# A change to a kernel

A Trainium2 kernel in raw Bass. Each change is traced through the code before it is run; then its result is given, and at the end why.

## The inputs

From the reference program:

~~~python
kernel_name = 'mk_cond_resid_d1_seqx_r4_355262'
_drawn_inputs = setup_inputs
def setup_inputs(seed: int=0):
    np.random.seed(seed)
    _w = jnp.asarray
    def _rec_inputs():
        import jax
        import jax.numpy as jnp
        _rk = jax.random.key(seed)
        x = -0.000125 + 0.9999 * jax.random.normal(jax.random.fold_in(_rk, 1), (8, 512, 256), jnp.float32)
        _lenS = 512 - jax.random.randint(jax.random.fold_in(_rk, 7), (8,), 0, max(1, 512 // 4) + 1, jnp.int32)
        _lenS2 = 512 - jax.random.randint(jax.random.fold_in(_rk, 8), (8,), 0, max(1, 512 // 4) + 1, jnp.int32)
        cond_1024 = -0.00493535 + 1.00056 * jax.random.normal(jax.random.fold_in(_rk, 11), (8, 256), jnp.float32)
        return (x, cond_1024)
    x, cond_1024 = _rec_inputs()
    def _L0_cond_setup():
        import jax, jax.numpy as jnp
        import numpy as np
        import math
        N, T, D, H = (64, 128, 256, 256)
        def lstm_forward(x, h0, Wx, Wh, b):
            Hd = h0.shape[1]
            xW = jnp.einsum('ntd,dg->ntg', x, Wx) + b
            c0 = jnp.zeros_like(h0)
            def step(carry, xw_t):
                prev_h, prev_c = carry
                a = xw_t + prev_h @ Wh
                i = jax.nn.sigmoid(a[:, :Hd])
                f = jax.nn.sigmoid(a[:, Hd:2 * Hd])
                o = jax.nn.sigmoid(a[:, 2 * Hd:3 * Hd])
                g = jnp.tanh(a[:, 3 * Hd:])
                next_c = f * prev_c + i * g
                next_h = o * jnp.tanh(next_c)
                return ((next_h, next_c), next_h)
            (_, _), hs = jax.lax.scan(step, (h0, c0), jnp.swapaxes(xW, 0, 1))
            return jnp.swapaxes(hs, 0, 1)
        key = jax.random.key(seed)
        k1, k2, k3, k4 = jax.random.split(key, 4)
        x = jax.random.normal(k1, (N, T, D), dtype=jnp.float32)
        h0 = jax.random.normal(k2, (N, H), dtype=jnp.float32)
        Wx = jax.random.normal(k3, (D, 4 * H), dtype=jnp.float32) / math.sqrt(D)
        Wh = jax.random.normal(k4, (H, 4 * H), dtype=jnp.float32) / math.sqrt(H)
        b = jnp.zeros((4 * H,), dtype=jnp.float32)
        return {'x': x, 'h0': h0, 'Wx': Wx, 'Wh': Wh, 'b': b}
    _L0_cond_all = _L0_cond_setup()
    _L0_cond_in = {k: v for k, v in _L0_cond_all.items() if k in ('Wx', 'Wh', 'b')}
    del _L0_cond_all
    return {'x': x, 'cond_1024': cond_1024, 'L0_cond_Wx': _L0_cond_in['Wx'], 'L0_cond_Wh': _L0_cond_in['Wh'], 'L0_cond_b': _L0_cond_in['b']}
def setup_inputs(seed=0):
    import zlib
    import numpy as np
    out = dict(_drawn_inputs(seed))
    spreads = {'L0_cond_b': (0.0, 0.1)}
    factors = {}
    for name, (base, spread) in spreads.items():
        noise = np.random.default_rng([zlib.crc32(name.encode()), seed]).standard_normal(out[name].shape)
        drawn = base * np.exp(spread * noise) if base else spread * noise
        out[name] = jnp.asarray(drawn.astype(out[name].dtype))
    for name, factor in factors.items():
        out[name] = (out[name] * factor).astype(out[name].dtype)
    return out
~~~

## The kernel

This version passes the check below.

~~~python
import concourse.bass as bass
from concourse import mybir
from contextlib import ExitStack
def lstm_residual(nc, x, h0, Wx, Wh, b, out):
    fp32 = mybir.dt.float32
    bf16 = mybir.dt.bfloat16
    ALU = mybir.AluOpType
    ACT = mybir.ActivationFunctionType
    AX = mybir.AxisListType
    N, T, D = x.shape
    HID = h0.shape[1]
    P = 128
    KD = D // P
    C = HID // P
    G = 4
    REF_GATE = [3, 1, 0, 2]
    PARTS = 3
    TS = 16
    COLS = TS * N
    HALVES = 2
    STEPS = TS * HALVES
    TURNS = T // STEPS
    GROUPS = T // TS
    TILES = C * G
    PIECES = 2
    PS = TS // PIECES
    LOADS = G * PARTS
    EARLY = 7
    ctx = ExitStack()
    with ctx:
        def sb(name, shape, dt=fp32):
            return ctx.enter_context(nc.sbuf_tensor(name, shape, dt))
        def ps(name, shape, dt=fp32):
            return ctx.enter_context(nc.psum_tensor(name, shape, dt))
        def sem(name):
            return ctx.enter_context(nc.semaphore(name))
        wx = sb("wx", [P, KD, G * HID])
        wh = sb("wh", [P, C, G * HID])
        wh_rest = sb("wh_rest", [P, C, G * HID])
        wh_part = [sb(f"wh_part{p}", [P, C, G * HID], bf16) for p in range(PARTS)]
        bias_raw = sb("bias_raw", [P, TILES])
        bias = sb("bias", [P, TILES])
        ident = sb("ident", [P, P])
        ident_bf = sb("ident_bf", [P, P], bf16)
        x_rows = [sb(f"x_rows{h}", [COLS, D]) for h in range(HALVES)]
        xT = [sb(f"xT{h}", [P, KD, COLS]) for h in range(HALVES)]
        XZ = [sb(f"XZ{h}", [P, PARTS * TILES * COLS]) for h in range(HALVES)]
        h0_rows = sb("h0_rows", [N, HID])
        H = [sb(f"H{h}", [P, C * PARTS * COLS]) for h in range(HALVES)]
        H0 = sb("H_init", [P, C * PARTS * N])
        halves = sb("halves", [P, C, PS * N])
        h_half = [sb(f"h_half{p}", [P, C, PS * N]) for p in range(PIECES)]
        yT = sb("yT", [P, C, COLS])
        y_rows = sb("y_rows", [COLS, D])
        X = [[sb(f"X{p}{c}", [P, 1 + G, N]) for c in range(C)] for p in range(2)]
        FI = [sb(f"FI{c}", [P, 2, N]) for c in range(C)]
        Z = [[ps(f"Z{p}{c}", [P, 512]) for c in range(C)] for p in range(2)]
        XP = [ps(f"XP{p}", [P, 512]) for p in range(2)]
        xT_ps = ps("xT_ps", [P, 512])
        y_ps = ps("y_ps", [P, 512])
        SUMS = slice(PARTS * G * N, (PARTS + 1) * G * N)
        TANH_C = slice(SUMS.stop, SUMS.stop + N)
        wx_in = sem("wx_in")
        wh_in = sem("wh_in")
        bias_in = sem("bias_in")
        h0_in = sem("h0_in")
        x_in = [sem(f"x_in{h}") for h in range(HALVES)]
        consts_made = sem("consts_made")
        ident_bf_made = sem("ident_bf_made")
        bias_made = sem("bias_made")
        wh_split = sem("wh_split")
        h0_T = sem("h0_T")
        h0_copied = sem("h0_copied")
        H0_split = sem("H0_split")
        xT_made = sem("xT_made")
        xT_copied = sem("xT_copied")
        xp_made = sem("xp_made")
        xp_copied = sem("xp_copied")
        xz_rest = sem("xz_rest")
        z_done = [sem(f"z_done{c}") for c in range(C)]
        summed = [sem(f"summed{c}") for c in range(C)]
        gates_done = [sem(f"gates_done{c}") for c in range(C)]
        fi_done = [sem(f"fi_done{c}") for c in range(C)]
        S_done = [sem(f"S_done{c}") for c in range(C)]
        tanh_done = [sem(f"tanh_done{c}") for c in range(C)]
        H_done = [sem(f"H_done{c}") for c in range(C)]
        rest_done = [sem(f"rest_done{c}") for c in range(C)]
        state_done = [sem(f"state_done{c}") for c in range(C)]
        half_done = sem("half_done")
        yT_done = sem("yT_done")
        y_made = sem("y_made")
        y_copied = sem("y_copied")
        y_out = sem("y_out")
        H_val = [t[:, :].rearrange("q (c p t n) -> q c p t n", c=C, p=PARTS, t=TS) for t in H]
        H_up = [t[:, :].bitcast(bf16).rearrange("q (c p t n u) -> q c p t n u", c=C, p=PARTS, t=TS, u=2) for t in H]
        H0_val = H0[:, :].rearrange("q (p c n) -> q p c n", c=C, p=PARTS)
        H0_up = H0[:, :].bitcast(bf16).rearrange("q (p c n u) -> q p c n u", c=C, p=PARTS, u=2)
        XZ_val = [t[:, :].rearrange("q (p j t) -> q p j t", p=PARTS, j=TILES) for t in XZ]
        XZ_up = [t[:, :].bitcast(bf16).rearrange("q (p j t u) -> q p j t u", p=PARTS, j=TILES, u=2) for t in XZ]
        def gate_w(w, k, g, c):
            at = REF_GATE[g] * HID + c * P
            return w[:, k, at:at + P]
        MMS = TILES * KD
        def proj_step(m):
            return 1 + m * 12 // MMS
        block = ctx.enter_context(nc.Block())
        def turns(eng, body):
            body(0, True, False)
            with eng.Fori(1, TURNS - 1) as i:
                body(i, False, False)
            body(TURNS - 1, False, True)
        @block.sync
        def _(sp):
            def load_x(i, half):
                t0 = i * STEPS + half * TS
                src = x[:, bass.ds(t0, TS), :].rearrange("n t d -> t n d")
                sp.dma_start(x_rows[half][:, :], src).then_inc(x_in[half], 16)
            def store_y(t0):
                dst = out[:, bass.ds(t0, TS), :].rearrange("n t d -> t n d")
                sp.dma_start(dst, y_rows[:, :]).then_inc(y_out, 16)
            sp.dma_start(h0_rows[:, :], h0).then_inc(h0_in, 16)
            load_x(0, 0)
            sp.dma_start(wx[:, :, :], Wx.rearrange("(k p) n -> p k n", p=P)).then_inc(wx_in, 16)
            for g in range(G):
                for c in range(C):
                    at = REF_GATE[g] * HID + c * P
                    j = c * G + g
                    sp.dma_start(bias_raw[:, j:j + 1], b[at:at + P].rearrange("(p a) -> p a", a=1)).then_inc(bias_in, 16)
            load_x(0, 1)
            def body(i, first, last):
                for half in range(HALVES):
                    g = i * HALVES + half
                    if not last:
                        sp.wait_ge(xT_made, g + 1)
                        load_x(i + 1, half)
                    if not (first and half == 0):
                        sp.wait_ge(y_copied, g)
                        store_y(i * STEPS + half * TS - TS)
            turns(sp, body)
            sp.wait_ge(y_copied, GROUPS)
            store_y(T - TS)
            sp.wait_ge(y_out, 16 * GROUPS)
        @block.gpsimd
        def _(pool):
            nc.gpsimd.memset(ident[:, :], 0.0).then_inc(consts_made, 1)
            nc.gpsimd.memset(halves[:, :, :], 0.5).then_inc(consts_made, 1)
            pool.wait_ge(consts_made, 2)
            nc.gpsimd.affine_select(out=ident[:, :], in_=ident[:, :], compare_op=ALU.not_equal, fill=1.0, base=0,
                                    pattern=[[-1, P]], channel_multiplier=1).then_inc(consts_made, 1)
            def split_xz(g, half, j0, j1):
                lot = j0 // (j1 - j0)
                lots = TILES // (j1 - j0)
                pool.wait_ge(xp_copied, g * TILES + j1)
                for p in range(1, PARTS):
                    if p > 1:
                        pool.wait_ge(xz_rest, (g * lots + lot) * (PARTS - 1) + p - 1)
                    nc.gpsimd.tensor_tensor(XZ_val[half][:, p, j0:j1, :], XZ_val[half][:, p - 1, j0:j1, :],
                                            XZ_up[half][:, p - 1, j0:j1, :, 1], ALU.subtract).then_inc(xz_rest, 1)
            def residual(g, half, piece):
                done = g * TS + (piece + 1) * PS
                for c in range(C):
                    pool.wait_ge(H_done[c], done)
                if not (isinstance(g, int) and g == 0):
                    pool.wait_ge(y_made, g)
                pool.wait_ge(xT_copied, g + 1)
                s0, s1 = piece * PS, (piece + 1) * PS
                nc.gpsimd.tensor_tensor(h_half[piece][:, :, :], H_val[half][:, :, 0, s0:s1, :].rearrange("q c t n -> q c (t n)"),
                                        halves[:, :, :], ALU.mult).then_inc(half_done, 1)
                pool.wait_ge(half_done, g * PIECES + piece + 1)
                nc.gpsimd.tensor_tensor(yT[:, :, s0 * N:s1 * N], h_half[piece][:, :, :], xT[half][:, :, s0 * N:s1 * N],
                                        ALU.add).then_inc(yT_done, 1)
            for j in range(0, TILES, 2):
                split_xz(0, 0, j, j + 2)
            def body(i, first, last):
                for half in range(HALVES):
                    g = i * HALVES + half
                    more = not (last and half == 1)
                    if not (first and half == 0):
                        residual(g - 1, 1 - half, 1)
                    for j in range(0, TILES // 2, 2):
                        if more:
                            split_xz(g + 1, 1 - half, j, j + 2)
                    residual(g, half, 0)
                    for j in range(TILES // 2, TILES, 2):
                        if more:
                            split_xz(g + 1, 1 - half, j, j + 2)
            turns(pool, body)
            residual(GROUPS - 1, 1, 1)
        @block.scalar
        def _(act):
            act.dma_start(wh[:, :, :], Wh.rearrange("(k p) n -> p k n", p=P)).then_inc(wh_in, 16)
            def copy_xT(g, half):
                act.wait_ge(xT_made, g + 1)
                if not isinstance(g, int) or g >= 2:
                    act.wait_ge(yT_done, (g - 1) * PIECES)
                nc.scalar.activation(xT[half][:, :, :].rearrange("p k c -> p (k c)"), xT_ps[:, 0:KD * COLS],
                                     ACT.Copy).then_inc(xT_copied, 1)
            def copy_xp(g, half, j):
                act.wait_ge(xp_made, g * TILES + j + 1)
                nc.scalar.activation(XZ_val[half][:, 0, j, :], XP[j % 2][:, 0:COLS], ACT.Identity,
                                     bias=bias[:, j:j + 1], scale=1.0 if j % G == 0 else 0.5).then_inc(xp_copied, 1)
            def copy_y(g):
                act.wait_ge(y_made, g + 1)
                if not (isinstance(g, int) and g == 0):
                    act.wait_ge(y_out, 16 * g)
                nc.scalar.activation(y_rows[:, :], y_ps[:, 0:D], ACT.Copy).then_inc(y_copied, 1)
            act.wait_ge(h0_T, 1)
            nc.scalar.activation(H0[:, 0:C * N], y_ps[:, 0:C * N], ACT.Copy, scale=2.0).then_inc(h0_copied, 1)
            copy_xT(0, 0)
            act.wait_ge(bias_made, 2)
            for j in range(TILES):
                copy_xp(0, 0, j)
            def step(t, s):
                par = s % 2
                for c in range(C):
                    act.wait_ge(summed[c], t + 1)
                    nc.scalar.activation(X[par][c][:, 1:1 + G, :].rearrange("q g n -> q (g n)"),
                                         Z[par][c][:, SUMS],
                                         ACT.Tanh).then_inc(gates_done[c], 1)
                for c in range(C):
                    act.wait_ge(S_done[c], t + 2)
                    nc.scalar.activation(Z[par][c][:, TANH_C], X[1 - par][c][:, 0, :], ACT.Tanh,
                                         scale=0.5).then_inc(tanh_done[c], 1)
            def body(i, first, last):
                for half in range(HALVES):
                    g = i * HALVES + half
                    more = not (last and half == 1)
                    for s in range(TS):
                        step(i * STEPS + half * TS + s, s)
                        if s == 0 and more:
                            copy_xT(g + 1, 1 - half)
                        if s == 2 and not (first and half == 0):
                            copy_y(g - 1)
                        for j in range(TILES):
                            if more and proj_step(KD * j + KD - 1) + 1 == s:
                                copy_xp(g + 1, 1 - half, j)
            turns(act, body)
            copy_y(GROUPS - 1)
        @block.vector
        def _(dve):
            for c in range(C):
                nc.vector.memset(X[0][c][:, 0, :], 0.0).then_inc(S_done[c], 1)
            dve.wait_ge(consts_made, 3)
            nc.vector.tensor_copy(ident_bf[:, :], ident[:, :]).then_inc(ident_bf_made, 1)
            dve.wait_ge(bias_in, 16 * TILES)
            nc.vector.tensor_scalar(bias[:, :], bias_raw[:, :], 0.5, None, ALU.mult).then_inc(bias_made, 1)
            dve.wait_ge(bias_made, 1)
            nc.vector.tensor_copy(bias[:, 0:TILES:G], bias_raw[:, 0:TILES:G]).then_inc(bias_made, 1)
            dve.wait_ge(wh_in, 16)
            sig = slice(0, 3 * HID)
            tan = slice(3 * HID, 4 * HID)
            nc.vector.tensor_scalar(wh[:, :, sig], wh[:, :, sig], 0.25, None, ALU.mult).then_inc(wh_split, 1)
            nc.vector.tensor_scalar(wh[:, :, tan], wh[:, :, tan], 0.5, None, ALU.mult).then_inc(wh_split, 1)
            dve.wait_ge(wh_split, 2)
            nc.vector.tensor_copy(wh_part[0][:, :, :], wh[:, :, :]).then_inc(wh_split, 1)
            dve.wait_ge(wh_split, 3)
            nc.vector.tensor_tensor(wh_rest[:, :, :], wh[:, :, :], wh_part[0][:, :, :],
                                    ALU.subtract).then_inc(wh_split, 1)
            dve.wait_ge(wh_split, 4)
            nc.vector.tensor_copy(wh_part[1][:, :, :], wh_rest[:, :, :]).then_inc(wh_split, 1)
            dve.wait_ge(wh_split, 5)
            nc.vector.tensor_tensor(wh_part[2][:, :, :], wh_rest[:, :, :], wh_part[1][:, :, :],
                                    ALU.subtract).then_inc(wh_split, 1)
            dve.wait_ge(h0_copied, 1)
            for p in range(1, PARTS):
                if p > 1:
                    dve.wait_ge(H0_split, p - 1)
                nc.vector.tensor_tensor(H0_val[:, p, :, :], H0_val[:, p - 1, :, :], H0_up[:, p - 1, :, :, 1],
                                        ALU.subtract).then_inc(H0_split, 1)
            def add_parts(t, s, c):
                z = Z[s % 2][c]
                dve.wait_ge(z_done[c], t + 1)
                nc.vector.tensor_reduce(z[:, SUMS],
                                        z[:, 0:PARTS * G * N].rearrange("q (p m) -> q m p", p=PARTS),
                                        axis=AX.X, op=ALU.add).then_inc(summed[c], 1)
            def products(t, s, c):
                now = X[s % 2][c]
                dve.wait_ge(gates_done[c], t + 1)
                nc.vector.scalar_tensor_tensor(out=FI[c][:, :, :], in0=now[:, 2:4, :], scalar=1.0,
                                               in1=now[:, 0:2, :], op0=ALU.add, op1=ALU.mult).then_inc(fi_done[c], 1)
            def cell(t, s, c):
                dve.wait_ge(fi_done[c], t + 1)
                nc.vector.scalar_tensor_tensor(out=X[1 - s % 2][c][:, 0, :], in0=FI[c][:, 0, :], scalar=0.5,
                                               in1=FI[c][:, 1, :], op0=ALU.mult, op1=ALU.add).then_inc(S_done[c], 1)
            def state(t, half, s, c):
                dve.wait_ge(tanh_done[c], t + 1)
                nc.vector.scalar_tensor_tensor(out=H_val[half][:, c, 0, s, :], in0=X[s % 2][c][:, 4, :], scalar=1.0,
                                               in1=Z[s % 2][c][:, TANH_C], op0=ALU.add, op1=ALU.mult).then_inc(H_done[c], 1)
            def rest(t, half, s, c, p, before, after):
                dve.wait_ge(before, t + 1)
                nc.vector.tensor_tensor(H_val[half][:, c, p + 1, s, :], H_val[half][:, c, p, s, :],
                                        H_up[half][:, c, p, s, :, 1], ALU.subtract).then_inc(after, 1)
            def step(t, half, s):
                add_parts(t, s, 0)
                products(t, s, 0)
                add_parts(t, s, 1)
                cell(t, s, 0)
                products(t, s, 1)
                state(t, half, s, 0)
                cell(t, s, 1)
                rest(t, half, s, 0, 0, H_done[0], rest_done[0])
                rest(t, half, s, 0, 1, rest_done[0], state_done[0])
                state(t, half, s, 1)
                rest(t, half, s, 1, 0, H_done[1], rest_done[1])
                rest(t, half, s, 1, 1, rest_done[1], state_done[1])
            def body(i, first, last):
                for half in range(HALVES):
                    if not first:
                        dve.wait_ge(half_done, (i * HALVES + half - 1) * PIECES)
                    for s in range(TS):
                        step(i * STEPS + half * TS + s, half, s)
            turns(dve, body)
        @block.tensor
        def _(pe):
            def transpose_x(g, half, i):
                pe.wait_ge(x_in[half], 16 * (i + 1))
                if not (isinstance(g, int) and g == 0):
                    pe.wait_ge(xT_copied, g)
                for k in range(KD):
                    last = nc.tensor.transpose(xT_ps[:, k * COLS:(k + 1) * COLS], x_rows[half][:, k * P:(k + 1) * P],
                                               ident[:, :])
                last.then_inc(xT_made, 1)
            def project(g, half, m):
                j, k = divmod(m, KD)
                if m == 0:
                    pe.wait_ge(xT_copied, g + 1)
                if k == 0 and not (isinstance(g, int) and g == 0 and j < 2):
                    pe.wait_ge(xp_copied, g * TILES + j - 1)
                mm = nc.tensor.matmul(XP[j % 2][:, 0:COLS], gate_w(wx, k, j % G, j // G), xT[half][:, k, :],
                                      start=k == 0, stop=k == KD - 1)
                if k == KD - 1:
                    mm.then_inc(xp_made, 1)
            def transpose_y(g):
                pe.wait_ge(yT_done, (g + 1) * PIECES)
                if not (isinstance(g, int) and g == 0):
                    pe.wait_ge(y_copied, g)
                for c in range(C):
                    last = nc.tensor.transpose(y_ps[:, c * P:(c + 1) * P], yT[:, c, :], ident[:, :])
                last.then_inc(y_made, 1)
            def open_step(g, half, s):
                if s == 0:
                    pe.wait_ge(xz_rest, (g + 1) * (TILES // 2) * (PARTS - 1))
                for c in range(C):
                    nc.tensor.matmul(Z[s % 2][c][:, 0:PARTS * G * N], ident_bf[:, :],
                                     XZ_up[half][:, :, c * G:(c + 1) * G, s * N:(s + 1) * N, 1],
                                     start=True, stop=False, skip_group_check=True)
            def recur(s, k, c, first, end, moving, last_k):
                z = Z[s % 2][c][:, 0:PARTS * G * N].rearrange("q (p g n) -> q p g n", p=PARTS, g=G)
                for n in range(first, end):
                    g, part = divmod(n, PARTS)
                    mm = nc.tensor.matmul(z[:, :, g, :], gate_w(wh_part[part], k, g, c), moving, start=False,
                                          stop=last_k, skip_group_check=True)
                if last_k:
                    mm.then_inc(z_done[c], 1)
            pe.wait_ge(consts_made, 3)
            pe.wait_ge(h0_in, 16)
            for c in range(C):
                mm = nc.tensor.transpose(y_ps[:, c * N:(c + 1) * N], h0_rows[:, c * P:(c + 1) * P], ident[0:N, 0:N])
            mm.then_inc(h0_T, 1)
            transpose_x(0, 0, 0)
            pe.wait_ge(wx_in, 16)
            for m in range(MMS):
                project(0, 0, m)
            pe.wait_ge(ident_bf_made, 1)
            open_step(0, 0, 0)
            pe.wait_ge(wh_split, 6)
            def body(i, first, last):
                for half in range(HALVES):
                    g = i * HALVES + half
                    more = not (last and half == 1)
                    for s in range(TS):
                        t = i * STEPS + half * TS + s
                        start = first and half == 0 and s == 0
                        if start:
                            moving = [H0_up[:, :, k, :, 1] for k in range(C)]
                        elif s == 0:
                            moving = [H_up[1 - half][:, k, :, TS - 1, :, 1] for k in range(C)]
                        else:
                            moving = [H_up[half][:, k, :, s - 1, :, 1] for k in range(C)]
                        if start:
                            pe.wait_ge(H0_split, PARTS - 1)
                        else:
                            pe.wait_ge(state_done[0], t)
                        recur(s, 0, 0, 0, LOADS, moving[0], False)
                        recur(s, 0, 1, 0, EARLY, moving[0], False)
                        if not start:
                            pe.wait_ge(state_done[1], t)
                        recur(s, 1, 0, 0, LOADS, moving[1], True)
                        recur(s, 0, 1, EARLY, LOADS, moving[0], False)
                        recur(s, 1, 1, 0, LOADS, moving[1], True)
                        if s < TS - 1:
                            open_step(g, half, s + 1)
                        elif more:
                            open_step(g + 1, 1 - half, 0)
                        if s == 0 and more:
                            transpose_x(g + 1, 1 - half, i + half)
                        if s == 1 and not (first and half == 0):
                            transpose_y(g - 1)
                        for m in range(MMS):
                            if more and proj_step(m) == s:
                                project(g + 1, 1 - half, m)
            turns(pe, body)
            transpose_y(GROUPS - 1)
_INS = ["x", "cond_1024", "L0_cond_Wx", "L0_cond_Wh", "L0_cond_b"]
_OUT = ((8, 512, 256), "float32")
def kernel(**inputs):
    import numpy as _np
    import concourse.bacc as _bacc
    from concourse import mybir as _mybir
    from concourse.bass_utils import run_bass_kernel_spmd as _run
    nc = _bacc.Bacc("TRN2", target_bir_lowering=False, num_devices=1)
    arrays, args = {}, []
    for name in _INS:
        a = _np.ascontiguousarray(inputs[name])
        arrays[f"in_{name}"] = a
        args.append(nc.dram_tensor(f"in_{name}", a.shape, _mybir.dt.from_np(a.dtype), kind="ExternalInput").ap())
    args.append(nc.dram_tensor("out_0", _OUT[0], _mybir.dt.from_np(_np.dtype(_OUT[1])), kind="ExternalOutput").ap())
    lstm_residual(nc, *args)
    r = _run(nc, [arrays], core_ids=[0])
    return r.results[0]["out_0"]
~~~

## The check

Each version is built for the chip and then run in the instruction-level simulator with its race detector on. The run must end, and the outputs must be finite and agree with the reference within bounds. A version can fail by a data race, a semaphore race, a deadlock, NaN or inf, wrong values, a read of memory that it has not written, or a refusal by the build. The simulator fills memory that was never written with NaN and refuses most reads of bytes that still belong to an earlier tile.

## Change 1, to the kernel above

~~~diff
--- before.py
+++ after.py
@@ -24,8 +24,9 @@
     TILES = C * G
     PIECES = 2
     PS = TS // PIECES
-    LOADS = G * PARTS
-    EARLY = 7
+    FIRST = G - 1
+    LOADS = FIRST * PARTS
+    EARLY = 5
     ctx = ExitStack()
     with ctx:
         def sb(name, shape, dt=fp32):
@@ -54,12 +55,15 @@
         y_rows = sb("y_rows", [COLS, D])
         X = [[sb(f"X{p}{c}", [P, 1 + G, N]) for c in range(C)] for p in range(2)]
         FI = [sb(f"FI{c}", [P, 2, N]) for c in range(C)]
+        o_sum = [sb(f"o_sum{c}", [P, N]) for c in range(C)]
         Z = [[ps(f"Z{p}{c}", [P, 512]) for c in range(C)] for p in range(2)]
-        XP = [ps(f"XP{p}", [P, 512]) for p in range(2)]
-        xT_ps = ps("xT_ps", [P, 512])
-        y_ps = ps("y_ps", [P, 512])
-        SUMS = slice(PARTS * G * N, (PARTS + 1) * G * N)
+        ZO = [ps(f"ZO{c}", [P, 512]) for c in range(C)]
+        XP = ps("XP", [P, 512])
+        T_ps = ps("T_ps", [P, 512])
+        ZCOLS = slice(0, PARTS * FIRST * N)
+        SUMS = slice(ZCOLS.stop, ZCOLS.stop + FIRST * N)
         TANH_C = slice(SUMS.stop, SUMS.stop + N)
+        OCOLS = slice(0, PARTS * N)
         wx_in = sem("wx_in")
         wh_in = sem("wh_in")
         bias_in = sem("bias_in")
@@ -78,6 +82,9 @@
         xp_copied = sem("xp_copied")
         xz_rest = sem("xz_rest")
         z_done = [sem(f"z_done{c}") for c in range(C)]
+        o_done = [sem(f"o_done{c}") for c in range(C)]
+        o_summed = [sem(f"o_summed{c}") for c in range(C)]
+        o_tanh = [sem(f"o_tanh{c}") for c in range(C)]
         summed = [sem(f"summed{c}") for c in range(C)]
         gates_done = [sem(f"gates_done{c}") for c in range(C)]
         fi_done = [sem(f"fi_done{c}") for c in range(C)]
@@ -100,9 +107,7 @@
         def gate_w(w, k, g, c):
             at = REF_GATE[g] * HID + c * P
             return w[:, k, at:at + P]
-        MMS = TILES * KD
-        def proj_step(m):
-            return 1 + m * 12 // MMS
+        PROJ = 2
         block = ctx.enter_context(nc.Block())
         def turns(eng, body):
             body(0, True, False)
@@ -193,19 +198,19 @@
                 act.wait_ge(xT_made, g + 1)
                 if not isinstance(g, int) or g >= 2:
                     act.wait_ge(yT_done, (g - 1) * PIECES)
-                nc.scalar.activation(xT[half][:, :, :].rearrange("p k c -> p (k c)"), xT_ps[:, 0:KD * COLS],
+                nc.scalar.activation(xT[half][:, :, :].rearrange("p k c -> p (k c)"), T_ps[:, 0:KD * COLS],
                                      ACT.Copy).then_inc(xT_copied, 1)
             def copy_xp(g, half, j):
                 act.wait_ge(xp_made, g * TILES + j + 1)
-                nc.scalar.activation(XZ_val[half][:, 0, j, :], XP[j % 2][:, 0:COLS], ACT.Identity,
+                nc.scalar.activation(XZ_val[half][:, 0, j, :], XP[:, 0:COLS], ACT.Identity,
                                      bias=bias[:, j:j + 1], scale=1.0 if j % G == 0 else 0.5).then_inc(xp_copied, 1)
             def copy_y(g):
                 act.wait_ge(y_made, g + 1)
                 if not (isinstance(g, int) and g == 0):
                     act.wait_ge(y_out, 16 * g)
-                nc.scalar.activation(y_rows[:, :], y_ps[:, 0:D], ACT.Copy).then_inc(y_copied, 1)
+                nc.scalar.activation(y_rows[:, :], T_ps[:, 0:D], ACT.Copy).then_inc(y_copied, 1)
             act.wait_ge(h0_T, 1)
-            nc.scalar.activation(H0[:, 0:C * N], y_ps[:, 0:C * N], ACT.Copy, scale=2.0).then_inc(h0_copied, 1)
+            nc.scalar.activation(H0[:, 0:C * N], T_ps[:, 0:C * N], ACT.Copy, scale=2.0).then_inc(h0_copied, 1)
             copy_xT(0, 0)
             act.wait_ge(bias_made, 2)
             for j in range(TILES):
@@ -214,10 +219,12 @@
                 par = s % 2
                 for c in range(C):
                     act.wait_ge(summed[c], t + 1)
-                    nc.scalar.activation(X[par][c][:, 1:1 + G, :].rearrange("q g n -> q (g n)"),
+                    nc.scalar.activation(X[par][c][:, 1:G, :].rearrange("q g n -> q (g n)"),
                                          Z[par][c][:, SUMS],
                                          ACT.Tanh).then_inc(gates_done[c], 1)
                 for c in range(C):
+                    act.wait_ge(o_summed[c], t + 1)
+                    nc.scalar.activation(X[par][c][:, G, :], o_sum[c][:, :], ACT.Tanh).then_inc(o_tanh[c], 1)
                     act.wait_ge(S_done[c], t + 2)
                     nc.scalar.activation(Z[par][c][:, TANH_C], X[1 - par][c][:, 0, :], ACT.Tanh,
                                          scale=0.5).then_inc(tanh_done[c], 1)
@@ -232,7 +239,7 @@
                         if s == 2 and not (first and half == 0):
                             copy_y(g - 1)
                         for j in range(TILES):
-                            if more and proj_step(KD * j + KD - 1) + 1 == s:
+                            if more and s == PROJ + j:
                                 copy_xp(g + 1, 1 - half, j)
             turns(act, body)
             copy_y(GROUPS - 1)
@@ -270,9 +277,12 @@
             def add_parts(t, s, c):
                 z = Z[s % 2][c]
                 dve.wait_ge(z_done[c], t + 1)
-                nc.vector.tensor_reduce(z[:, SUMS],
-                                        z[:, 0:PARTS * G * N].rearrange("q (p m) -> q m p", p=PARTS),
+                nc.vector.tensor_reduce(z[:, SUMS], z[:, ZCOLS].rearrange("q (p m) -> q m p", p=PARTS),
                                         axis=AX.X, op=ALU.add).then_inc(summed[c], 1)
+            def add_o_parts(t, c):
+                dve.wait_ge(o_done[c], t + 1)
+                nc.vector.tensor_reduce(o_sum[c][:, :], ZO[c][:, OCOLS].rearrange("q (p m) -> q m p", p=PARTS),
+                                        axis=AX.X, op=ALU.add).then_inc(o_summed[c], 1)
             def products(t, s, c):
                 now = X[s % 2][c]
                 dve.wait_ge(gates_done[c], t + 1)
@@ -283,6 +293,7 @@
                 nc.vector.scalar_tensor_tensor(out=X[1 - s % 2][c][:, 0, :], in0=FI[c][:, 0, :], scalar=0.5,
                                                in1=FI[c][:, 1, :], op0=ALU.mult, op1=ALU.add).then_inc(S_done[c], 1)
             def state(t, half, s, c):
+                dve.wait_ge(o_tanh[c], t + 1)
                 dve.wait_ge(tanh_done[c], t + 1)
                 nc.vector.scalar_tensor_tensor(out=H_val[half][:, c, 0, s, :], in0=X[s % 2][c][:, 4, :], scalar=1.0,
                                                in1=Z[s % 2][c][:, TANH_C], op0=ALU.add, op1=ALU.mult).then_inc(H_done[c], 1)
@@ -292,15 +303,17 @@
                                         H_up[half][:, c, p, s, :, 1], ALU.subtract).then_inc(after, 1)
             def step(t, half, s):
                 add_parts(t, s, 0)
+                add_parts(t, s, 1)
                 products(t, s, 0)
-                add_parts(t, s, 1)
+                add_o_parts(t, 0)
                 cell(t, s, 0)
                 products(t, s, 1)
+                add_o_parts(t, 1)
+                cell(t, s, 1)
                 state(t, half, s, 0)
-                cell(t, s, 1)
                 rest(t, half, s, 0, 0, H_done[0], rest_done[0])
+                state(t, half, s, 1)
                 rest(t, half, s, 0, 1, rest_done[0], state_done[0])
-                state(t, half, s, 1)
                 rest(t, half, s, 1, 0, H_done[1], rest_done[1])
                 rest(t, half, s, 1, 1, rest_done[1], state_done[1])
             def body(i, first, last):
@@ -316,53 +329,71 @@
                 pe.wait_ge(x_in[half], 16 * (i + 1))
                 if not (isinstance(g, int) and g == 0):
                     pe.wait_ge(xT_copied, g)
+                    if not isinstance(g, int) or g > 2:
+                        pe.wait_ge(y_copied, g - 2)
                 for k in range(KD):
-                    last = nc.tensor.transpose(xT_ps[:, k * COLS:(k + 1) * COLS], x_rows[half][:, k * P:(k + 1) * P],
+                    last = nc.tensor.transpose(T_ps[:, k * COLS:(k + 1) * COLS], x_rows[half][:, k * P:(k + 1) * P],
                                                ident[:, :])
                 last.then_inc(xT_made, 1)
-            def project(g, half, m):
-                j, k = divmod(m, KD)
-                if m == 0:
+            def project(g, half, j):
+                if j == 0:
                     pe.wait_ge(xT_copied, g + 1)
-                if k == 0 and not (isinstance(g, int) and g == 0 and j < 2):
-                    pe.wait_ge(xp_copied, g * TILES + j - 1)
-                mm = nc.tensor.matmul(XP[j % 2][:, 0:COLS], gate_w(wx, k, j % G, j // G), xT[half][:, k, :],
-                                      start=k == 0, stop=k == KD - 1)
-                if k == KD - 1:
-                    mm.then_inc(xp_made, 1)
-            def transpose_y(g):
+                if not (isinstance(g, int) and g == 0 and j == 0):
+                    pe.wait_ge(xp_copied, g * TILES + j)
+                for k in range(KD):
+                    mm = nc.tensor.matmul(XP[:, 0:COLS], gate_w(wx, k, j % G, j // G), xT[half][:, k, :],
+                                          start=k == 0, stop=k == KD - 1)
+                mm.then_inc(xp_made, 1)
+            def transpose_y(g, with_x=True):
                 pe.wait_ge(yT_done, (g + 1) * PIECES)
                 if not (isinstance(g, int) and g == 0):
                     pe.wait_ge(y_copied, g)
-                for c in range(C):
-                    last = nc.tensor.transpose(y_ps[:, c * P:(c + 1) * P], yT[:, c, :], ident[:, :])
+                pe.wait_ge(xT_copied, g + 3 if with_x else GROUPS)
+                for c in range(C):
+                    last = nc.tensor.transpose(T_ps[:, c * P:(c + 1) * P], yT[:, c, :], ident[:, :])
                 last.then_inc(y_made, 1)
             def open_step(g, half, s):
                 if s == 0:
                     pe.wait_ge(xz_rest, (g + 1) * (TILES // 2) * (PARTS - 1))
                 for c in range(C):
-                    nc.tensor.matmul(Z[s % 2][c][:, 0:PARTS * G * N], ident_bf[:, :],
-                                     XZ_up[half][:, :, c * G:(c + 1) * G, s * N:(s + 1) * N, 1],
+                    nc.tensor.matmul(Z[s % 2][c][:, ZCOLS], ident_bf[:, :],
+                                     XZ_up[half][:, :, c * G:c * G + FIRST, s * N:(s + 1) * N, 1],
+                                     start=True, stop=False, skip_group_check=True)
+            def open_o(t, half, s, any_before):
+                for c in range(C):
+                    if any_before:
+                        pe.wait_ge(o_summed[c], t)
+                    nc.tensor.matmul(ZO[c][:, OCOLS], ident_bf[:, :],
+                                     XZ_up[half][:, :, c * G + FIRST, s * N:(s + 1) * N, 1],
                                      start=True, stop=False, skip_group_check=True)
             def recur(s, k, c, first, end, moving, last_k):
-                z = Z[s % 2][c][:, 0:PARTS * G * N].rearrange("q (p g n) -> q p g n", p=PARTS, g=G)
+                z = Z[s % 2][c][:, ZCOLS].rearrange("q (p g n) -> q p g n", p=PARTS, g=FIRST)
                 for n in range(first, end):
                     g, part = divmod(n, PARTS)
                     mm = nc.tensor.matmul(z[:, :, g, :], gate_w(wh_part[part], k, g, c), moving, start=False,
                                           stop=last_k, skip_group_check=True)
                 if last_k:
                     mm.then_inc(z_done[c], 1)
+            def recur_o(c, moving):
+                z = ZO[c][:, OCOLS].rearrange("q (p n) -> q p n", p=PARTS)
+                for k in range(C):
+                    for part in wh_part:
+                        mm = nc.tensor.matmul(z, gate_w(part, k, FIRST, c), moving[k], start=False,
+                                              stop=k == C - 1, skip_group_check=True)
+                mm.then_inc(o_done[c], 1)
             pe.wait_ge(consts_made, 3)
             pe.wait_ge(h0_in, 16)
             for c in range(C):
-                mm = nc.tensor.transpose(y_ps[:, c * N:(c + 1) * N], h0_rows[:, c * P:(c + 1) * P], ident[0:N, 0:N])
+                mm = nc.tensor.transpose(T_ps[:, c * N:(c + 1) * N], h0_rows[:, c * P:(c + 1) * P], ident[0:N, 0:N])
             mm.then_inc(h0_T, 1)
+            pe.wait_ge(h0_copied, 1)
             transpose_x(0, 0, 0)
             pe.wait_ge(wx_in, 16)
-            for m in range(MMS):
-                project(0, 0, m)
+            for j in range(TILES):
+                project(0, 0, j)
             pe.wait_ge(ident_bf_made, 1)
             open_step(0, 0, 0)
+            open_o(0, 0, 0, False)
             pe.wait_ge(wh_split, 6)
             def body(i, first, last):
                 for half in range(HALVES):
@@ -388,6 +419,8 @@
                         recur(s, 1, 0, 0, LOADS, moving[1], True)
                         recur(s, 0, 1, EARLY, LOADS, moving[0], False)
                         recur(s, 1, 1, 0, LOADS, moving[1], True)
+                        for c in range(C):
+                            recur_o(c, moving)
                         if s < TS - 1:
                             open_step(g, half, s + 1)
                         elif more:
@@ -395,12 +428,16 @@
                         if s == 0 and more:
                             transpose_x(g + 1, 1 - half, i + half)
                         if s == 1 and not (first and half == 0):
-                            transpose_y(g - 1)
-                        for m in range(MMS):
-                            if more and proj_step(m) == s:
-                                project(g + 1, 1 - half, m)
+                            transpose_y(g - 1, more)
+                        for j in range(TILES):
+                            if more and s == PROJ + j:
+                                project(g + 1, 1 - half, j)
+                        if s < TS - 1:
+                            open_o(t + 1, half, s + 1, True)
+                        elif more:
+                            open_o(t + 1, 1 - half, 0, True)
             turns(pe, body)
-            transpose_y(GROUPS - 1)
+            transpose_y(GROUPS - 1, False)
 _INS = ["x", "cond_1024", "L0_cond_Wx", "L0_cond_Wh", "L0_cond_b"]
 _OUT = ((8, 512, 256), "float32")
 def kernel(**inputs):
~~~

### Trace

1. The diff, hunk by hunk.
- Constants: FIRST=3, LOADS=9, EARLY=5.
- Memory: new SBUF `o_sum[c]` [128,8]. PSUM is `Z` (4), `ZO` (2), `XP` (1), `T_ps` (1). ZCOLS is 0..72, SUMS 72..96, TANH_C 96..104, OCOLS 0..24.
- Semaphores: `o_done`, `o_summed`, `o_tanh`, one per c. `proj_step` gives way to PROJ=2.
- ScalarE: `copy_xT`, `copy_y` and the h0 copy read `T_ps`; `copy_xp` reads the single `XP`. Gate tanh covers X[1:4]; a separate tanh goes from `o_sum` to X[4].
- VectorE: `add_parts` is narrowed, `add_o_parts` is new, `state` gains a wait, and the step is reordered.
- TensorE: new waits in `transpose_x`, `project`, `transpose_y`; new `open_o` and `recur_o`; a wait on `h0_copied`.

2. Space and shapes. PSUM is 4+2+1+1 = 8 banks, exactly the eight of 2 KiB. SBUF grows by two [128,8] fp32 tiles. `open_step` writes 72 columns from a moving operand of 3×3×8 = 72, in (p, g, n) order. `recur` views the same columns as "q (p g n)" with g=3, and the reduce's m = 24 matches SUMS and X[1:4]. `open_o` writes 24 columns from [3, 8]; `recur_o` views them as (p n). All fit.

3. Gate meaning. REF_GATE is [3,1,0,2], so X1=g, X2=f, X3=i, X4=o. `products` uses X[2:4] and X[0:2], none of them o. `recur_o` takes `gate_w(part, k, FIRST, c)`, gate 2, which is o; `open_o` takes tile c*4+3, also o. It runs 2 k × 3 parts, as the shared chain did. EARLY=5 splits n as 0..5 and 5..9, covering all nine. Values are preserved.

4. Accumulation bits. The Trainium skill's PSUM page says a first_mm matmul clears the bits over the whole bank, and later ones add where bits are set. Does a `start=True` land between a group's matmuls? `ZO[c]` is a bank of its own: `open_o` starts it once, then six `start=False` matmuls follow. Z banks alternate by s%2 and c. No clear falls inside a group.

5. `ZO` reuse. At step t `recur_o(c)` raises `o_done[c]` to t+1 on its last matmul; the skill says matmuls complete in program order. VectorE waits for t+1, reduces, and raises `o_summed[c]` to t+1. `open_o(t + 1, ...)` waits `pe.wait_ge(o_summed[c], t)` with its own t being t+1. For t=0, `open_o(0, 0, 0, False)` needs no wait. The last step opens nothing. TensorE and VectorE never share a `ZO` bank at one time.

6. `o_sum` and X[4] reuse. Could VectorE overwrite `o_sum` at t+1 while ScalarE still reads it? `state(t)` runs `dve.wait_ge(o_tanh[c], t + 1)` first, and `add_o_parts(t+1)` follows, so no. X[par][4] is rewritten at t+2; the path is `state(t)` → H_done → rest → `state_done` → `recur` and `recur_o` → `o_done` → `o_summed` → ScalarE. Closed by `pe.wait_ge(state_done[c], t)` for c = 0 and 1.

7. Z banks under the new step order. `add_parts` for c=1 now precedes `products` for c=0, but each `add_parts` waits its own `z_done`. Between `summed[c]` and `tanh_done[c]`, VectorE touches only SBUF, `ZO` or the other c's bank, so ScalarE has Z[par][c] alone. `open_step(s+1)` writes Z[1-par], last used at step t-1; both `state_done` waits at step t come after TANH_C was read. At t=0 Z[1] is untouched.

8. Cycle within one step. VectorE: sum0, sum1, products0, o0, cell0, products1, o1, cell1, state0, rest, state1, rests. ScalarE: gates0, gates1, o-tanh0, c-tanh0, o-tanh1, c-tanh1. o-tanh0 needs only o0, which needs gates0 and TensorE's `recur_o(0)`, issued without waiting on ScalarE work of step t. c-tanh0 needs cell0; o-tanh1 needs o1, which precedes the wait in state0. Each wait points backwards, so there is no cycle. The rest chain still waits `H_done`, then `rest_done`.

9. `T_ps` sharing, the likeliest trouble. Prologue: h0 transposes, ScalarE copy, `pe.wait_ge(h0_copied, 1)`, then `transpose_x(0)`. In group g, s=0, `transpose_x(g+1)` waits `xT_copied` ≥ g+1 and `y_copied` ≥ g-1.
- g=0 and g=1 write x groups 1 and 2. No y transpose has preceded either, so skipping for argument ≤ 2 is right.
- g=2: argument 3 waits `y_copied` ≥ 1; y(0) was transposed in group 1. Correct.
- g=30: argument 31 waits 29; the last y was number 28. Correct.

10. The other direction. At s=1 `transpose_y(g-1)` waits `xT_copied` ≥ g+2, the count after `copy_xT(g+1)`. For g=1 that is 3, after copies 0, 1, 2. For g=30 it is 32. For g=31 `more` is False and the wait is GROUPS = 32, already reached. The final `transpose_y(31, False)` waits `y_copied` 31, `yT_done` 64 and `xT_copied` 32. Every write of `T_ps` follows the last read.

11. Does that close a loop? TensorE at s=1 of group g needs `copy_xT(g+1)`, which ScalarE issues after its step s=0. It needs `yT_done` ≥ 2g, from `residual(g-1, ..., 1)`, which needs `H_done` ≥ 16g, `y_made` ≥ g-1 and `xT_copied` ≥ g. All come from earlier groups. The `y_copied` ≥ g-1 wait needs `copy_y(g-2)`, issued in group g-1 at s=2, whose `y_out` comes from a store in an earlier group. No loop.

12. Single `XP`. `project(j)` at s=2+j waits `xp_copied` ≥ (g+1)*8+j in calling terms. j=0 needs all earlier groups; j=7 at s=9 needs seven copies of this one. ScalarE copies tile j at the same s after its step, waiting `xp_made`. TensorE's project sits before `open_o` and does not need that step's ScalarE work. In the prologue j=0 skips and j=1 waits 1, matched by `copy_xp(0, 0, j)`. Tile 7 is ready at s=9, well before `open_step(g+1)` at s=15 waits `xz_rest` = 8(g+2).

13. XZ overwrite through `open_o`'s later read. The last read of XZ[half] for group g is `open_o` at the end of s=14. The next `copy_xp` into it waits `xp_made` from a project in group g+1, later in TensorE's order. For s=0 reads, `open_step` has already waited `xz_rest`. Closed.

14. Weighing. No value, bank or count fault was found. The riskiest new access is the alternating x and y transposes in one `T_ps`, closed by `pe.wait_ge(y_copied, g - 2)` and `pe.wait_ge(xT_copied, g + 3 if with_x else GROUPS)`. The forecast is a pass.

Verdict before the run: it passes the check (chance of passing: 91 in 100).

### Result

The version passed the check.

## Why change 1 passed

A near version failed with a data race:

~~~text
PsumBankConflict: PSUM bank conflict (core 0): PE WRITE(T_ps) and the earlier Activation READ(T_ps) both use PSUM bank 7, partitions 0-31, and nothing orders them: the earlier instruction is Activation instruction #2 and engine PE is only synchronized with Activation instructions through #0.
Prior Instruction I-425 : ACT Activation wait:S[h0_T]>=1 out=[dt.float32@H_init_set:[[48, 128], [1, 16]]] in=[dt.float32@T_ps_set:[[512, 128], [1, 16]], 0, 2, 0] func=ActivationFunctionType.Copy  update:S[h0_copied]++1
[cut]
~~~

From that version to this one:

~~~diff
--- before.py
+++ after.py
@@ -330,6 +330,6 @@
                 if not (isinstance(g, int) and g == 0):
                     pe.wait_ge(xT_copied, g)
-                    if not isinstance(g, int) or g > 1:
-                        pe.wait_ge(y_copied, g - 1)
+                    if not isinstance(g, int) or g > 2:
+                        pe.wait_ge(y_copied, g - 2)
                 for k in range(KD):
                     last = nc.tensor.transpose(T_ps[:, k * COLS:(k + 1) * COLS], x_rows[half][:, k * P:(k + 1) * P],
@@ -387,4 +387,5 @@
                 mm = nc.tensor.transpose(T_ps[:, c * N:(c + 1) * N], h0_rows[:, c * P:(c + 1) * P], ident[0:N, 0:N])
             mm.then_inc(h0_T, 1)
+            pe.wait_ge(h0_copied, 1)
             transpose_x(0, 0, 0)
             pe.wait_ge(wx_in, 16)
~~~

The riskiest edit merges `xT_ps` and `y_ps` into one bank, `T_ps`. In the prologue TensorE transposes h0 into `T_ps`, ScalarE copies it to `H0`, and `transpose_x(0, 0, 0)` rewrites the same bank. `transpose_x` has no `T_ps` wait when g is 0, so `pe.wait_ge(h0_copied, 1)` is what orders the rewrite after the copy.

The near version lacked that line. Its message names the prior instruction, the Activation Copy into `H_init` that updates `h0_copied`, against a PE write of `T_ps` in bank 7. Before the merge, h0 sat in `y_ps` and x in `xT_ps`, separate PSUM tensors, so this write could not meet that read.

The rule comes from the message and from the Trainium skill's PSUM page: two engines on one bank and quadrant need an order, and the hardware does not arbitrate.

The other hunk corrects a different matter. With `y_copied` awaited to g - 1, `transpose_x(2)` at s=0 of group 1 would want `y_copied` 1, but `transpose_y(0)` follows on the same queue at s=1. That is likely a deadlock; the message shown reports only the race. With `g - 2`, and `xT_copied, g + 3` on the other side, x and y alternate in `T_ps`.

The trace in hindsight. The forecast was right. Step 9 decided it: it follows h0 transposes, ScalarE copy and `pe.wait_ge(h0_copied, 1)`, then checks `y_copied` at arguments 3 and 31; step 10 covers the reverse direction. Recounted, argument 31 waits 29, met by y(0) to y(28), and the xT waits reach 3 and 32 as stated. The pass settles, for the simulator, the doubts over the shared `T_ps`, the single `XP` and the cycle check of steps 8 and 11. Step 14 names the x and y alternation as the riskiest access, whereas the failure shown sat at the h0 handover that step 9 had also closed.

To carry over. To carry over, when two PSUM tensors are merged into one bank, list every writer and reader in order, the prologue included, and check that each write comes after a wait that shows the preceding reader complete, on that reader's semaphore or through a path that follows it as `state_done` does here, at a count reachable before that write in its own queue.
